# A change to a kernel

A Trainium2 kernel in raw Bass. Each change is traced through the code before it is run; then its result is given, and at the end why.

## The inputs

The reference program's inputs, by name, type and shape:

~~~text
x: float32 [100000, 128]
src: int32 [50000]
dst: int32 [50000]
edge_attr_10: float32 [50000, 10]
edge_weight: float32 [50000]
L0_gnn_W1_l: float32 [128, 128]
L0_gnn_b1_l: float32 [128]
L0_gnn_W1_r: float32 [128, 128]
L0_gnn_W2_l: float32 [128, 128]
L0_gnn_b2_l: float32 [128]
L0_gnn_W2_r: float32 [128, 128]
L1_gnn_Wl: float32 [4, 128, 128]
L1_gnn_Wr: float32 [4, 128, 128]
L1_gnn_b: float32 [4, 128]
L2_gnn_W0: float32 [128, 128]
L2_gnn_b0: float32 [128]
L2_gnn_W1: float32 [128, 128]
L2_gnn_b1: float32 [128]
L2_gnn_att: float32 [4, 32]
L2_gnn_scale: float32 [128]
L2_gnn_offset: float32 [128]
L3_gnn_Wq: float32 [128, 128]
L3_gnn_bq: float32 [128]
L3_gnn_Wk: float32 [128, 128]
L3_gnn_bk: float32 [128]
L3_gnn_Wv: float32 [128, 128]
L3_gnn_bv: float32 [128]
L3_gnn_We: float32 [128, 10]
L3_gnn_Wskip: float32 [128, 128]
L3_gnn_bskip: float32 [128]
L3_gnn_gamma: float32 [128]
L3_gnn_beta: float32 [128]
~~~

## The kernel

This version passes the check below. Parts that the changes do not touch are left out, as marked.

~~~python
from contextlib import ExitStack
import concourse.bass as bass
from concourse import mybir
F32 = mybir.dt.float32
I32 = mybir.dt.int32
U8 = mybir.dt.uint8
BF16 = mybir.dt.bfloat16
F16 = mybir.dt.float16
ALU = mybir.AluOpType
ACT = mybir.ActivationFunctionType
AX_X = mybir.AxisListType.X
P = 128
RPP = 4
GROUP = P * RPP
UNIT = 2 * GROUP
CPB = 4
BLOCK = P * CPB
BIG = 1e30
LN_EPS = 1e-5
LOW_BITS = 9
DIGITS = 1 << LOW_BITS
# ... lines 22 to 34 stand in the diff
    E = io["src"].shape[0]
    D = io["x"].shape[1]
    EDIM = io["edge_attr_10"].shape[1]
    HEADS, HDIM = io["L2_gnn_att"].shape
    assert D == P and HEADS * HDIM == D
    Stage.every = []
    UNITS = N // UNIT
    TAILP = (N - UNITS * UNIT - GROUP) // RPP
    assert UNITS * UNIT + GROUP + TAILP * RPP == N and 0 < TAILP <= P
    BLOCKS = -(-E // BLOCK)
# ... lines 45 to 48 left out
    RESTE = E - FULLB * BLOCK
    assert FULLB == BLOCKS - 1 and 1 < RESTE < BLOCK
    NOWHERE = 1 << 17
    assert N <= NOWHERE and NOWHERE >> LOW_BITS < DIGITS
# ... lines 53 to 59 stand in the diff
    v1 = [io["L1_gnn_Wr"][k] for k in range(4)]
    c1 = [io["L1_gnn_b"][k:k + 1, :] for k in range(4)]
    def row(v):
        return v.unsqueeze(0)
    ROUNDS = [
        (SAGE, "norm", x_in, None, node_a, io["L0_gnn_W1_l"], io["L0_gnn_W1_r"], row(io["L0_gnn_b1_l"])),
        (SAGE, "norm_ln", node_a, x_in, node_x, io["L0_gnn_W2_l"], io["L0_gnn_W2_r"], row(io["L0_gnn_b2_l"])),
        (SAGE, "relu", node_x, None, node_a, w1[0], v1[0], c1[0]),
        (SAGE, "relu", node_a, None, node_b, w1[1], v1[1], c1[1]),
        (SAGE, "relu", node_b, None, node_a, w1[2], v1[2], c1[2]),
        (SAGE, "relu_ln", node_a, node_x, node_b, w1[3], v1[3], c1[3]),
# ... lines 71 to 73 left out
    NR = len(ROUNDS)
# ... lines 75 to 79 left out
    all_dense = list(range(NR))
    all_store = list(range(NR + 1))
    tails = {k: [r for r in range(NR) if ROUNDS[r][1] == k] for k in ("norm", "norm_ln", "relu", "relu_ln", "gat", "tr")}
    norm_rounds = tails["norm"] + tails["norm_ln"]
# ... lines 84 to 89 stand in the diff
        def sb2(name, shape, dt=F32):
            return [sb(f"{name}{k}", shape, dt) for k in range(2)]
        def sem(name):
# ... lines 93 to 102 stand in the diff
        attr_dram = nc.dram_tensor("attr_dram", [EPAD, EDIM], F32).ap()
        ident = sb("ident", [P, P])
        score_ones = sb("score_ones", [P, P])
        head_mask = sb("head_mask", [P, P])
# ... lines 107 to 125 left out
        scale_bc, offset_bc = sb("scale_bc", [P, P]), sb("offset_bc", [P, P])
# ... lines 127 to 177 left out
        attr_t = sb2("attr_t", [EDIM, BLOCK])
        wt_bc = sb2("wt_bc", [P, BLOCK])
        start_neg = sb2("start_neg", [P, BLOCK + 1])
        logit_raw = sb2("logit_raw", [P, BLOCK])
        logit = sb2("logit", [P, BLOCK])
        gdst_t = prod = logit
        full_max = sb2("full_max", [P, BLOCK])
        msg = full_max
        expd = sb2("expd", [P, BLOCK])
        carry = sb2("carry", [P, 4])
# ... lines 188 to 194 stand in the diff
        small = sb("small", [P, 6, 2 * RPP])
        small2 = sb("small2", [P, 6, 2 * RPP])
        spark = sb("spark", [1, 2])
        st6, mv = sb("st6", [P, 2 * RPP, 6]), sb("mv", [P, 2 * RPP, 2])
        pe_bank = [ctx.enter_context(nc.psum_tensor(f"edge_bank{k}", [P, BLOCK], F32)) for k in range(4)]
        ht_bank = [ctx.enter_context(nc.psum_tensor(f"ht_bank{k}", [P, GROUP], F32)) for k in range(2)]
        o_bank = [ctx.enter_context(nc.psum_tensor(f"o_bank{k}", [P, GROUP], F32)) for k in range(2)]
        filled, loaded, prep, prep_pe, prep_act, prep_pool = (sem(n) for n in ("filled", "loaded", "prep", "prep_pe", "prep_act", "prep_pool"))
        zeroed, keep_out, keep_in, padded, tables_done = (sem(n) for n in ("zeroed", "keep_out", "keep_in", "padded", "tables_done"))
        key_ready = sem("key_ready")
        ends_in = sem("ends_in")
        keep_ready = sem("keep_ready")
        att_ready = sem("att_ready")
        last_start, first_start = sem("last_start"), sem("first_start")
        last_start_t, first_start_t = sem("last_start_t"), sem("first_start_t")
        tab_ready, tab_t = sem("tab_ready"), sem("tab_t")
        tab_used = sem("tab_used")
        sort_ready, sort_t, sort_used = sem("sort_ready"), sem("sort_t"), sem("sort_used")
        hot = sem("hot")
        counted = [sem(f"counted{k}") for k in range(CPB)]
        ranked, placed = sem("ranked"), sem("placed")
        slot_ready = [sem(f"slot_ready{q}") for q in range(2)]
        rec_out = [sem(f"rec_out{q}") for q in range(2)]
        rec_in = sem("rec_in")
        bn_var, bn_coef = sem("bn_var"), sem("bn_coef")
        pool_turn, sp_turn, dve_turn = sem("pool_turn"), sem("sp_turn"), sem("dve_turn")
        gidx_ready = Stage([sem(f"gidx_ready{q}") for q in range(2)], all_edges, PAIRS + 1)
# ... lines 222 to 247 left out
        mm_ready = unit_stage("mm_ready", all_store)
        sum_ready = unit_stage("sum_ready", all_dense)
        sq_ready = unit_stage("sq_ready", norm_rounds)
        ss_ready = unit_stage("ss_ready", norm_rounds)
        nrm_ready = both_stage("nrm_ready", norm_rounds)
        t1_ready = unit_stage("t1_ready", t1_rounds)
        t2_ready = unit_stage("t2_ready", ln_rounds)
        var_ready = both_stage("var_ready", ln_rounds)
        sd_ready = both_stage("sd_ready", ln_rounds)
        gvar_ready = both_stage("gvar_ready", tails["gat"])
# ... lines 258 to 266 stand in the diff
        scale_step = sem("scale_step")
        edge_steps = sem("edge_steps")
        unit_steps = sem("unit_steps")
        class Steps:
            def __init__(self, dve, semaphore, base, count, iteration, per=None):
                per = count if per is None else per
                self.dve, self.sem, self.value, self.n, self.count = dve, semaphore, base + iteration * per, 0, count
            def mark(self, instruction):
                instruction.then_inc(self.sem, 1)
                self.n += 1
            def wait(self):
                self.dve.wait_ge(self.sem, self.value + self.n)
            def done(self, instruction):
                self.mark(instruction)
                self.wait()
            def end(self):
# ... lines 283 to 288 stand in the diff
                p = width(u, s)
                return t[first:first + p * RPP].rearrange("(p j) f -> p (j f)", j=RPP)
            return unit_rows(t)[bass.ds(u, 1), s].rearrange("o p f -> (o p) f")
        def width(u, s):
            return TAILP if isinstance(u, int) and u == UNITS and s == 1 else P
        def flat(t, p=P):
            return t[0:p].rearrange("p j f -> p (j f)")
        def bc_rows(t, p):
            return t[0:p].unsqueeze(1).to_broadcast([p, RPP, P])
# ... lines 298 to 339 left out
        def _(sp):
            sp.wait_ge(filled, FILLS)
            dst, src = io["dst"], io["src"]
            def load(to, of):
                sp.dma_start(to, of).then_inc(loaded, 16)
# ... lines 345 to 391 left out
            for r in range(NR):
                kind, tail, h_of, res_of, _, _, _, _ = ROUNDS[r]
                if r > 0:
                    for s in range(2):
                        sp.wait_ge(stored[s], stored.at(r, 0))
                        sp.sem_inc(sp_turn, 1)
# ... lines 398 to 406 left out
                def load_weights(i, q, r=r):
                    sp.wait_ge(sums_ready[q], sums_ready.at(r, i))
                    sp.sem_inc(sp_turn, 1)
                    sp.dma_start(wt_bc[q][:], weight_v[bass.ds(i, 1), q].to_broadcast([P, BLOCK])).then_inc(extra_in[q], 16)
                def load_attr(i, r=r):
                    for q in range(2):
                        sp.wait_ge(at_ready[q], at_ready.at(r, i))
                        sp.sem_inc(sp_turn, 1)
                        sp.dma_start(attr[q][:], attr_v[bass.ds(i, 1), q].rearrange("o p k f -> (o p) k f")).then_inc(extra_in[q], 16)
                def before_units(i, r=r):
                    for q in range(2):
                        sp.wait_ge(scattered[q], scattered.at(r, i))
                    sp.sem_inc(sp_turn, 1)
                def load_h(u, r=r, h_of=h_of):
                    for s in range(2):
                        sp.wait_ge(htp_ready[s], htp_ready.at(r, u))
                        sp.sem_inc(sp_turn, 1)
                        sp.dma_start(flat(h_in[s], width(u, s)), group_dram(h_of, u, s)).then_inc(h_loaded[s], 16)
                def unit(u, r=r, res_of=res_of):
                    for s in range(2):
                        sp.wait_ge(sum_ready[s], sum_ready.at(r, u))
                        sp.sem_inc(sp_turn, 1)
                        sp.dma_start(flat(agg_in[s], width(u, s)), group_dram(agg[order(r)], u, s)).then_inc(agg_loaded[s], 16)
                    if res_of is not None:
                        for s in range(2):
                            sp.wait_ge(t2_ready[s], t2_ready.at(r, u))
                            sp.sem_inc(sp_turn, 1)
                            sp.dma_start(flat(res_in[s], width(u, s)), group_dram(res_of, u, s)).then_inc(res_loaded[s], 16)
# ... lines 435 to 444 left out
            for s in range(2):
                sp.wait_ge(stored[s], stored.at(r, 0))
                sp.sem_inc(sp_turn, 1)
            def out_unit(u, turn):
                for s in range(2):
                    sp.wait_ge(t2_ready[s], t2_ready.at(r, u))
                    sp.sem_inc(sp_turn, 1)
                    sp.dma_start(flat(agg_in[s], width(u, s)), group_dram(node_x, u, s)).then_inc(agg_loaded[s], 16)
# ... lines 453 to 458 left out
        def _(pool):
# ... lines 460 to 471 left out
            for n in range(2):
                with pool.Fori(0, PAIRS) as i:
                    for q in range(2):
                        pool.wait_ge(slot_ready[q], n * PAIRS + i + 2)
                        pool.sem_inc(pool_turn, 1)
# ... lines 477 to 481 left out
            for r in range(NR):
                kind, _, h_of, _, _, _, _, _ = ROUNDS[r]
                if r > 0:
                    for s in range(2):
                        pool.wait_ge(stored[s], stored.at(r, 0))
                def gathers(q, r=r, kind=kind, h_of=h_of):
                    for k in range(CPB):
                        pool.indirect_dma_start(gath[q][:, k, :], None, h_of,
                                                bass.IndirectOffsetOnAxis(g_idx[q][:, k:k + 1], 0)).then_inc(gathered[q], 16)
# ... lines 491 to 537 left out
        def _(pe):
# ... lines 539 to 548 left out
            def transposed(tables, semaphore):
                for t, bank in tables:
                    for k in range(CPB):
                        last = pe.transpose(bank[:, k * BLOCKS:(k + 1) * BLOCKS], t[:, k * P:(k + 1) * P],
# ... lines 553 to 558 left out
            for t in range(2):
# ... lines 560 to 565 left out
                for n in range(2):
# ... lines 567 to 574 left out
                    for m in range(2):
                        for first in range(0, width_n, P):
                            last = min(first + P, width_n)
# ... lines 578 to 612 left out
            for r in range(NR):
                kind, tail = ROUNDS[r][0:2]
                def sage_pair(i, r=r):
                    for q in range(2):
                        pe.wait_ge(gathered[q], gathered.at(r, i + 1))
                        pe.wait_ge(run_ready[q], run_ready.at(r, i))
                        for k in range(CPB):
                            last = pe.transpose(pe_bank[q][:, k * P:(k + 1) * P], gath[q][:, k, :], ident[:])
                        last.then_inc(gt_ready[q], 1)
                    for q in range(2):
                        pe.wait_ge(run_ready[q], run_ready.at(r, i + 1))
                        pe.wait_ge(y_ready[q], y_ready.at(r, i))
                        for k in range(CPB):
                            last = pe.matmul(pe_bank[2 + q][:, k * P:(k + 1) * P], run[q][:, k * P:(k + 1) * P],
                                             w_l[r][:], start=True, stop=True, skip_group_check=True)
                        last.then_inc(yp_ready[q], 1)
                def rows_out(i, q, r):
# ... lines 630 to 632 left out
                    for k in range(CPB):
                        last = pe.matmul(pe_bank[2 + q][:, k * HEADS:(k + 1) * HEADS], den[q][:, k * P:(k + 1) * P],
                                         head_pick[:], start=True, stop=True, skip_group_check=True)
                    last.then_inc(yp_ready[q], 1)
                def gat_front(i, q, r=r):
                    pe.wait_ge(gathered[q], gathered.at(r, i + 1))
                    pe.wait_ge(y_ready[q], y_ready.at(r, i))
                    for k in range(CPB):
                        last = pe.transpose(pe_bank[q][:, k * P:(k + 1) * P], gath[q][:, k, :], ident[:])
                    last.then_inc(gt_ready[q], 1)
# ... lines 643 to 645 left out
                def tr_front(i, q, r=r):
# ... lines 647 to 651 left out
                    for k in range(CPB):
                        last = pe.transpose(pe_bank[2 + q][:, k * P:(k + 1) * P], gath_d[q][:, k, :], ident[:])
                    last.then_inc(gt_ready[q], 1)
                    pe.wait_ge(extra_in[q], extra_in.at(r, i + 1))
                    pe.wait_ge(gts_ready[q], gts_ready.at(r, i + 1))
                    for k in range(CPB):
                        last = pe.transpose(pe_bank[q][0:EDIM, k * P:(k + 1) * P], attr[q][:, k, :], ident[:])
                    last.then_inc(at_ready[q], 1)
# ... lines 660 to 686 left out
                def front(u, r=r, tail=tail):
                    for s in range(2):
# ... lines 689 to 693 left out
                        for j in range(RPP):
                            last = pe.transpose(ht_bank[s][:, j * P:j * P + p], h_in[s][0:p, j, :], ident[0:p, 0:p])
                        last.then_inc(htp_ready[s], 1)
                    for s in range(2):
# ... lines 698 to 702 left out
                        for j in range(RPP):
                            last = pe.matmul(o_bank[s][0:p, j * P:(j + 1) * P], h_t[s][:, j, 0:p], w_r[r][:],
                                             start=False, stop=j == RPP - 1, skip_group_check=True)
                        last.then_inc(mm_ready[s], 1)
                def unit(u, r=r, tail=tail):
                    if not isinstance(u, int) or u + 1 <= UNITS:
                        front(u + 1)
                    if tail == "tr":
                        for s in range(2):
                            p = width(u, s)
                            pe.wait_ge(out_ready[s], out_ready.at(r, u + 1))
                            if not isinstance(u, int) or u + 1 <= UNITS:
                                pe.wait_ge(ht_ready[s], ht_ready.at(r, u + 2))
                            for j in range(RPP):
                                last = pe.transpose(ht_bank[s][:, j * P:j * P + p], h_out[s][0:p, j, :], ident[0:p, 0:p])
                            last.then_inc(hot_ready[s], 1)
# ... lines 719 to 728 left out
            def out_front(u):
                for s in range(2):
# ... lines 731 to 733 left out
                    for j in range(RPP):
                        last = pe.transpose(ht_bank[s][:, j * P:j * P + p], h_in[s][0:p, j, :], ident[0:p, 0:p])
                    last.then_inc(htp_ready[s], 1)
                for s in range(2):
                    p = width(u, s)
                    pe.wait_ge(ht_ready[s], ht_ready.at(r, u + 1))
                    pe.wait_ge(t2_ready[s], t2_ready.at(r, u))
                    for j in range(RPP):
                        last = pe.transpose(o_bank[s][0:p, j * P:(j + 1) * P], h_t[s][:, j, 0:p], ident[:])
                    last.then_inc(mm_ready[s], 1)
# ... lines 744 to 747 left out
        def _(act):
# ... lines 749 to 752 left out
            for to, bank, col in ([(w0_t, pe_bank[0], 0), (w_r[R_GAT], pe_bank[0], P), (wq_t, pe_bank[1], 0),
                                                 (wk_t, pe_bank[1], P), (wv_t, pe_bank[2], 0), (w_r[R_TR], pe_bank[2], P)]):
                act.wait_ge(prep_pe, 7)
                act.activation(to[:], bank[:, col:col + P], ACT.Copy).then_inc(prep_act, 1)
            act.activation(we_t[:], pe_bank[3][0:EDIM, 0:P], ACT.Copy).then_inc(prep_act, 1)
            act.wait_ge(prep_pe, 8)
            act.activation(w_att[:], o_bank[0][:, 0:P], ACT.Copy).then_inc(prep_act, 1)
            act.activation(cols[:, C_BATT:C_BATT + 1], o_bank[0][:, P:P + 1], ACT.Copy).then_inc(prep_act, 1)
# ... lines 761 to 766 stand in the diff
                        act.wait_ge(yp_ready[q], yp_ready.at(r, i + 1))
                        act.wait_ge(scattered[q], scattered.at(r, i))
                        for k in range(CPB):
                            last = act.activation(y_rows[q][:, k, :], pe_bank[2 + q][:, k * P:(k + 1) * P], ACT.Copy,
                                                  scale=inv[:, bass.ds(2 * i + q, 1), k])
                        last.then_inc(y_ready[q], 1)
                def start_marks(i, q, r):
                    act.wait_ge(shift_ready[q], shift_ready.at(r, i))
                    act.activation(start_neg[q][:, 0:BLOCK], keep[:, bass.ds((2 * i + q) * BLOCK, BLOCK)], ACT.Copy,
                                   scale=BIG, bias=-BIG).then_inc(neg_ready[q], 1)
# ... lines 777 to 780 left out
                def gat_front(i, q, r=r):
# ... lines 782 to 786 left out
                    act.activation(logit_raw[q][:], pe_bank[q][:], ACT.Identity,
                                   bias=cols[:, C_BATT:C_BATT + 1]).then_inc(raw_ready[q], 1)
# ... lines 789 to 794 left out
                def tr_keys(i, q, r=r):
# ... lines 796 to 799 left out
                    act.activation(logit_raw[q][:], pe_bank[q][:], ACT.Identity,
                                   bias=cols[:, C_BK:C_BK + 1]).then_inc(raw_ready[q], 1)
# ... lines 802 to 823 left out
                def store(u, s, r, h_to):
                    act.wait_ge(out_ready[s], out_ready.at(r, u + 1))
                    act.dma_start(group_dram(h_to, u, s), flat(h_out[s], width(u, s))).then_inc(stored[s], 16)
# ... lines 827 to 833 left out
                def unit(u, r=r, tail=tail, h_to=h_to):
# ... lines 835 to 837 left out
                    if tail in ("norm", "norm_ln"):
                        for s in range(2):
                            p = width(u, s)
                            act.wait_ge(sum_ready[s], sum_ready.at(r, u + 1))
                            act.activation(sq[s][0:p], total[s][0:p], ACT.Square).then_inc(sq_ready[s], 1)
                            if tail == "norm_ln":
                                act.activation(t1[s][0:p], total[s][0:p], ACT.Relu).then_inc(t1_ready[s], 1)
                    if tail in ("relu", "tr"):
                        for s in range(2):
                            p = width(u, s)
                            act.wait_ge(sum_ready[s], sum_ready.at(r, u + 1))
                            act.wait_ge(stored[s], stored.at(r, u))
                            if tail == "tr":
                                act.wait_ge(hot_ready[s], hot_ready.at(r, u))
                            act.activation(h_out[s][0:p], total[s][0:p], ACT.Relu).then_inc(out_ready[s], 1)
                    if tail == "gat":
                        for s in range(2):
                            p = width(u, s)
                            act.wait_ge(sum_ready[s], sum_ready.at(r, u + 1))
# ... lines 857 to 866 stand in the diff
                        for s in range(2):
                            p = width(u, s)
# ... lines 869 to 884 stand in the diff
                def normalised(u, s, r, of=t2, turn=0):
                    p = width(u, s)
                    act.wait_ge(rs_ready[0], rs_ready.at(r, u + 1))
                    act.wait_ge(stored[s], stored.at(r, u))
                    for j in range(RPP):
                        last = act.activation(h_out[s][0:p, j, :], of[s][0:p, j, :], ACT.Identity,
                                              scale=small2[0:p, 2 + 2 * turn, s * RPP + j:s * RPP + j + 1],
                                              bias=small2[0:p, 3 + 2 * turn, s * RPP + j:s * RPP + j + 1])
                    last.then_inc(out_ready[s], 1)
                def fetch(function, before):
                    act.wait_ge(fetched, before + 1)
# ... lines 896 to 902 left out
                if kind == GAT:
                    for q in range(2):
                        gat_front(0, q)
# ... lines 906 to 911 stand in the diff
            act.wait_ge(bn_coef, 1)
            def out_front(u):
                for s in range(2):
                    p = width(u, s)
                    act.wait_ge(htp_ready[s], htp_ready.at(r, u + 1))
                    act.wait_ge(mm_ready[s], mm_ready.at(r, u))
                    act.activation(h_t[s][:, :, 0:p], ht_bank[s][:].rearrange("p (j n) -> p j n", j=RPP)[:, :, 0:p],
                                   ACT.Identity, scale=bn_work[:, 4:5], bias=bn_work[:, 5:6]).then_inc(ht_ready[s], 1)
            def finished(u, turn):
# ... lines 921 to 933 left out
            for s in range(2):
                act.wait_ge(stored[s], stored.at(r, UNITS + 1))
        @block.vector
        def _(dve):
# ... lines 938 to 944 left out
            def done(instruction):
                instruction.then_inc(prep, 1)
                n[0] += 1
                dve.wait_ge(prep, n[0])
# ... lines 949 to 955 left out
                dve.memset(idx[q][:, BLOCKS:BLOCKS + 2, :], 0)
            dve.memset(before_f[:], float(NW + 1))
            dve.memset(after_f[:], float(NW))
# ... lines 959 to 964 stand in the diff
            done(dve.memset(carry_row[:], 0.0))
            dve.wait_ge(loaded, 16 * len(LOADS))
            done(dve.tensor_scalar(att_rep[:], head_mask[:], cols[:, C_ATT:C_ATT + 1], None, ALU.mult))
            dve.sem_inc(att_ready, 1)
            dve.wait_ge(prep_pool, 8)
            for part in range(3):
                done(dve.tensor_copy(b_low[:], b_rep[:]))
                done(dve.tensor_copy(b_wide[:], b_low[:]))
                if part == 0:
                    done(dve.tensor_scalar(b_parts[:], b_wide[:], ident[0:3, 0:1], None, ALU.mult))
# ... lines 975 to 983 left out
            def build_tables(t):
                dve.sem_inc(key_ready, 1)
# ... lines 986 to 991 left out
                dve.sem_inc(keep_ready, 1)
# ... lines 993 to 997 left out
                if t == 0:
# ... lines 999 to 1001 left out
                    dve.sem_inc(last_start, 1)
# ... lines 1003 to 1005 left out
                    dve.sem_inc(first_start, 1)
# ... lines 1007 to 1012 left out
                dve.sem_inc(tab_ready, 1)
# ... lines 1014 to 1023 left out
                dve.sem_inc(tab_used, 1)
            build_tables(0)
            for semaphore in (*counted, placed, *slot_ready):
                dve.sem_inc(semaphore, 1)
            for n_pass in range(2):
# ... lines 1029 to 1035 left out
                dve.sem_inc(sort_ready, 1)
# ... lines 1037 to 1040 left out
                dve.sem_inc(sort_used, 1)
# ... lines 1042 to 1053 left out
                def place_pair(i, final):
                    for q in range(2):
                        b = 2 * i + q
                        for k in range(CPB):
# ... lines 1058 to 1062 left out
                            dve.tensor_tensor_reduce(picked[:, 0:width_n], onehot[k][:, 0:width_n], pe_bank[2 + k % 2][:, 0:width_n],
                                                     1.0, 0.0, ALU.mult, ALU.add, place_f[:, k:k + 1]).then_inc(placed, 1)
# ... lines 1065 to 1084 left out
            for stage in Stage.every:
                for semaphore in stage.sems:
                    if stage.step == 1:
                        dve.sem_inc(semaphore, 1)
            dve.sem_inc(fetched, 1)
            dve.sem_inc(edge_steps, 1)
            dve.sem_inc(unit_steps, 1)
            dve.sem_inc(tables_done, 1)
            esteps, usteps = 1, 1
# ... lines 1094 to 1100 stand in the diff
                    dve.tensor_copy(g_idx[q][:], idx[order(r)][:, q, 0:2 * CPB]).then_inc(gidx_ready[q], 1)
                def next_gather(i, q, r):
                    dve.wait_ge(gathered[q], gathered.at(r, i + 1))
                    if ROUNDS[r][0] == TR:
                        dve.wait_ge(gathered_d[q], gathered_d.at(r, i + 1))
                    dve.tensor_copy(g_idx[q][:], idx[order(r)][:, bass.ds(2 * i + 2 + q, 1), 0:2 * CPB].rearrange("p o k -> p (o k)")
                                    ).then_inc(gidx_ready[q], 1)
                def next_scatter(i, q, r):
                    dve.wait_ge(scattered[q], scattered.at(r, i))
                    dve.tensor_copy(s_idx[q][:], idx[order(r)][:, bass.ds(2 * i + q, 1), 2 * CPB:3 * CPB].rearrange("p o k -> p (o k)")
# ... lines 1111 to 1113 left out
                def sage_pair(i, r=r):
                    for q in range(2):
# ... lines 1116 to 1119 left out
                        dve.tensor_tensor_scan(run[q][:], keep_of(i, q), pe_bank[q][:], run[1 - q][:, BLOCK - 1:BLOCK],
                                               ALU.mult, ALU.add).then_inc(run_ready[q], 1)
                        next_scatter(i, q, r)
                def maxima(i, q, r, st, logits):
                    before = 1 - q
# ... lines 1125 to 1133 left out
                def sums(i, q, r, st, values, bias_col, weighted_by):
                    before = 1 - q
# ... lines 1136 to 1148 left out
                    dve.tensor_tensor_scan(num[q][:], keep_of(i, q), msg[q][:], carry[q][:, 3:4], ALU.mult,
                                           ALU.add).then_inc(sums_ready[q], 1)
                def divided_rows(i, q, r, st):
# ... lines 1152 to 1155 left out
                    dve.tensor_tensor(y_rows[q][:].rearrange("p k (h d) -> p (k h) d", h=HEADS),
                                      pe_bank[q][:].rearrange("p (n d) -> p n d", d=HDIM),
                                      den_inv[q][:, 1].unsqueeze(2).to_broadcast([P, CPB * HEADS, HDIM]),
                                      ALU.mult).then_inc(y_ready[q], 1)
# ... lines 1160 to 1190 left out
                def tr_product(i, q, r=r):
                    dve.wait_ge(raw_ready[q], raw_ready.at(r, i + 1))
                    dve.scalar_tensor_tensor(prod[q][:], pe_bank[2 + q][:], cols[:, C_BQ:C_BQ + 1], logit_raw[q][:],
                                             ALU.add, ALU.mult).then_inc(prod_ready[q], 1)
# ... lines 1195 to 1204 left out
                def tr_pair(i, r=r, base=esteps, per=eper):
# ... lines 1206 to 1212 left out
                    if not (isinstance(i, int) and i == PAIRS - 1):
                        tr_product(i + 1, 0)
                    rows_done(i, 1, st)
                    st.end()
                def statistics(st, u, of, ready):
# ... lines 1218 to 1225 stand in the diff
                        p = width(u, s)
# ... lines 1227 to 1241 stand in the diff
                    for s in range(2):
                        p = width(u, s)
                        dve.wait_ge(mm_ready[s], mm_ready.at(r, u + 1))
                        dve.wait_ge(agg_loaded[s], agg_loaded.at(r, u + 1))
# ... lines 1246 to 1251 stand in the diff
                            dve.wait_ge(sq_ready[s], sq_ready.at(r, u + 1))
                            dve.tensor_reduce(small[0:p, 0, s * RPP:(s + 1) * RPP], sq[s][0:p], AX_X, ALU.add).then_inc(ss_ready[s], 1)
                        dve.wait_ge(nrm_ready[0], nrm_ready.at(r, u + 1))
                        st.done(dve.tensor_scalar(small[:, 2, :], small[:, 1, :], 1e-12, None, ALU.max))
                        st.done(dve.reciprocal(small[:, 5, :], small[:, 2, :]))
                        for s in range(2):
                            p = width(u, s)
                            if tail == "norm":
                                dve.wait_ge(stored[s], stored.at(r, u))
                                for j in range(RPP):
                                    last = dve.tensor_scalar(h_out[s][0:p, j, :], total[s][0:p, j, :], small[0:p, 5, s * RPP + j:s * RPP + j + 1],
                                                             0.0, ALU.mult, ALU.max)
                                last.then_inc(out_ready[s], 1)
                            else:
                                dve.wait_ge(t1_ready[s], t1_ready.at(r, u + 1))
# ... lines 1267 to 1273 stand in the diff
                        for s in range(2):
                            p = width(u, s)
# ... lines 1276 to 1287 stand in the diff
                        dve.scalar_tensor_tensor(small2[:, 0, :], mv[:, :, 0], -1.0, small[:, 2, :],
                                                 ALU.mult, ALU.mult).then_inc(grs_ready[0], 1)
                        for s in range(2):
                            p = width(u, s)
                            dve.wait_ge(res_loaded[s], res_loaded.at(r, u + 1))
                            st.mark(dve.tensor_tensor(res_in[s][0:p], res_in[s][0:p], bc_rows(offset_bc, p), ALU.add))
# ... lines 1294 to 1303 stand in the diff
                            g = 2 * u + s
                            dve.wait_ge(hot_ready[s], hot_ready.at(r, u + 1))
                            place = bn_stat[:, g, :] if isinstance(u, int) else bn_stat[:, bass.ds(g, 1), :].rearrange("p o c -> p (o c)")
                            dve.bn_stats(place, ht_bank[s][:].rearrange("p (j n) -> p j n", j=RPP)[:, :, 0:p]).then_inc(bn_ready[s], 1)
                    st.end()
                if kind == GAT:
                    gat_first()
# ... lines 1311 to 1316 stand in the diff
                dve.wait_ge(bn_ready[s], bn_ready.at(R_TR, UNITS + 1))
            done(dve.bn_aggr(bn_work[:, 0:2], bn_stat[:].rearrange("p g c -> p (g c)")))
            done(dve.tensor_scalar(bn_work[:, 2:3], bn_work[:, 1:2], 1e-5, None, ALU.add))
            dve.sem_inc(bn_var, 1)
            dve.wait_ge(prep_act, 10)
            done(dve.reciprocal(bn_work[:, 6:7], bn_work[:, 3:4]))
            done(dve.tensor_tensor(bn_work[:, 4:5], cols[:, C_GAMMA:C_GAMMA + 1], bn_work[:, 6:7], ALU.mult))
            done(dve.tensor_tensor(bn_work[:, 7:8], bn_work[:, 0:1], bn_work[:, 4:5], ALU.mult))
            done(dve.tensor_tensor(bn_work[:, 5:6], cols[:, C_BETA:C_BETA + 1], bn_work[:, 7:8], ALU.subtract))
            dve.sem_inc(bn_coef, 1)
            r = R_OUT
            oper = 2
            def out_scales(u, turn):
                scale = small2[:, 2 + 2 * turn, :]
                dve.wait_ge(sd_ready[0], sd_ready.at(r, u + 1))
                dve.reciprocal(scale, small[:, 4, :]).then_inc(scale_step, 1)
                dve.wait_ge(scale_step, u + 1)
                dve.scalar_tensor_tensor(small2[:, 3 + 2 * turn, :], mv[:, :, 0], -1.0, scale, ALU.mult, ALU.mult
                                         ).then_inc(rs_ready[0], 1)
            def out_unit(u, turn):
                st = Steps(dve, unit_steps, usteps, oper, u)
                of = (t2, total)[turn]
                for s in range(2):
                    p = width(u, s)
                    dve.wait_ge(mm_ready[s], mm_ready.at(r, u + 1))
                    dve.wait_ge(agg_loaded[s], agg_loaded.at(r, u + 1))
                    dve.wait_ge(out_ready[s], out_ready.at(r, u - 1))
                    dve.tensor_tensor(flat(of[s], p), o_bank[s][0:p, :], flat(agg_in[s], p), ALU.add).then_inc(t2_ready[s], 1)
                if not isinstance(u, int) or u > 0:
                    out_scales(u - 1, 1 - turn)
                def ready(s):
# ... lines 1348 to 1354 stand in the diff
            out_scales(UNITS, UNITS % 2)
_INS = ["x", "src", "dst", "edge_attr_10", "edge_weight", "L0_gnn_W1_l", "L0_gnn_b1_l", "L0_gnn_W1_r", "L0_gnn_W2_l",
        "L0_gnn_b2_l", "L0_gnn_W2_r", "L1_gnn_Wl", "L1_gnn_Wr", "L1_gnn_b", "L2_gnn_W0", "L2_gnn_b0", "L2_gnn_W1",
        "L2_gnn_b1", "L2_gnn_att", "L2_gnn_scale", "L2_gnn_offset", "L3_gnn_Wq", "L3_gnn_bq", "L3_gnn_Wk", "L3_gnn_bk",
        "L3_gnn_Wv", "L3_gnn_bv", "L3_gnn_We", "L3_gnn_Wskip", "L3_gnn_bskip", "L3_gnn_gamma", "L3_gnn_beta"]
def kernel(**inputs):
# ... lines 1361 to 1365 left out
    for name in _INS:
        a = _np.ascontiguousarray(inputs[name])
        arrays[f"in_{name}_dram"] = a
        io[name] = nc.dram_tensor(f"in_{name}_dram", a.shape, mybir.dt.from_np(a.dtype), kind="ExternalInput").ap()
# ... lines 1370 to 1373 left out
~~~

## The check

Each version is built for the chip and then run in the instruction-level simulator with its race detector on. The run must end, and the outputs must be finite and agree with the reference within bounds. A version can fail by a data race, a semaphore race, a deadlock, NaN or inf, wrong values, a read of memory that it has not written, or a refusal by the build. The simulator fills memory that was never written with NaN and refuses most reads of bytes that still belong to an earlier tile.

## Change 1, to the kernel above

~~~diff
--- before.py
+++ after.py
@@ -22,13 +22,13 @@
 REC = 4
 class Stage:
     every = []
-    def __init__(self, sems, rounds, per_round, step=1):
-        self.sems, self.rounds, self.per_round, self.step = sems, rounds, per_round, step
+    def __init__(self, sems, rounds, per_round, step=1, longer=()):
+        self.sems, self.rounds, self.per_round, self.step, self.longer = sems, rounds, per_round, step, longer
         Stage.every.append(self)
     def __getitem__(self, slot):
         return self.sems[slot]
     def at(self, r, n):
-        before = len([x for x in self.rounds if x < r]) * self.per_round
+        before = len([x for x in self.rounds if x < r]) * self.per_round + len([x for x in self.longer if x < r])
         return (n + before) * self.step + (self.step == 1)
 def gnn_kernel(nc, io, out):
     N = io["x"].shape[0]
@@ -53,7 +53,11 @@
     WIDTHS = [DIGITS, (NOWHERE >> LOW_BITS) + 8]
     SHIFT = UNIT.bit_length() - 1
     SAGE, GAT, TR = "sage", "gat", "tr"
-    dram = {n: nc.dram_tensor(n, [N, D], F32).ap() for n in ("node_a", "node_b", "node_x", "agg0", "agg1")}
+    SLOTS = 128
+    assert UNITS + 1 < SLOTS
+    roomy = {n: nc.dram_tensor(n, [SLOTS * UNIT, D], F32).ap() for n in ("node_a", "node_b", "node_x")}
+    dram = {n: roomy[n][0:N] for n in roomy}
+    dram.update({n: nc.dram_tensor(n, [N, D], F32).ap() for n in ("agg0", "agg1")})
     x_in, node_a, node_b, node_x = io["x"], dram["node_a"], dram["node_b"], dram["node_x"]
     agg = [dram["agg0"], dram["agg1"]]
     w1 = [io["L1_gnn_Wl"][k] for k in range(4)]
@@ -84,6 +88,8 @@
     t1_rounds = tails["norm_ln"] + tails["gat"]
     ln_rounds = sorted(tails["norm_ln"] + tails["relu_ln"] + tails["gat"] + [R_OUT])
     res_rounds = sorted(tails["norm_ln"] + tails["relu_ln"] + tails["gat"])
+    BEHIND = ("norm_ln", "relu_ln", "gat")
+    behind_rounds = sorted(r for k in BEHIND for r in tails[k])
     with ExitStack() as ctx:
         def sb(name, shape, dt=F32):
             return ctx.enter_context(nc.sbuf_tensor(name, shape, dt))
@@ -93,10 +99,10 @@
             return ctx.enter_context(nc.semaphore(name))
         def edge_stage(name, rounds, step=1):
             return Stage([sem(f"{name}{k}") for k in range(2)], rounds, PAIRS, step)
-        def both_stage(name, rounds):
-            return Stage([sem(name)], rounds, UNITS + 1)
-        def unit_stage(name, rounds, step=1):
-            return Stage([sem(f"{name}{k}") for k in range(2)], rounds, UNITS + 1, step)
+        def both_stage(name, rounds, longer=()):
+            return Stage([sem(name)], rounds, UNITS + 1, 1, longer)
+        def unit_stage(name, rounds, step=1, longer=()):
+            return Stage([sem(f"{name}{k}") for k in range(2)], rounds, UNITS + 1, step, longer)
         keep_dram = [nc.dram_tensor(f"keep_dram{t}", [EPAD], U8).ap() for t in range(2)]
         weight_dram = nc.dram_tensor("weight_dram", [EPAD], F32).ap()
         rec_dram = [nc.dram_tensor(f"rec_dram{t}", [EPAD, REC], F32).ap() for t in range(2)]
@@ -188,7 +194,8 @@
         den_inv = sb2("den_inv", [P, 2, CPB * HEADS])
         h_in, agg_in, res_in = sb2("h_in", [P, RPP, P]), sb2("agg_in", [P, RPP, P]), sb2("res_in", [P, RPP, P])
         h_t = sb2("h_t", [P, RPP, P])
-        total, t2 = sb2("total", [P, RPP, P]), sb2("t2", [P, RPP, P])
+        total, t2_both = sb2("total", [P, RPP, P]), sb2("t2", [P, 2, RPP, P])
+        t2 = [t[:, 0] for t in t2_both]
         t1, sq = ([zeros[:, (2 * n + k) * GROUP:(2 * n + k + 1) * GROUP].rearrange("p (j f) -> p j f", j=RPP)
                    for k in range(2)] for n in range(2))
         h_out = sb2("h_out", [P, RPP, P])
@@ -258,9 +265,10 @@
         gsd_ready = both_stage("gsd_ready", tails["gat"])
         grs_ready = both_stage("grs_ready", tails["gat"])
         gln_ready = unit_stage("gln_ready", tails["gat"])
-        rs_ready = both_stage("rs_ready", ln_rounds)
-        out_ready = unit_stage("out_ready", all_store)
-        stored = unit_stage("stored", all_store, 16)
+        rs_ready = both_stage("rs_ready", ln_rounds, behind_rounds)
+        rcp_ready = both_stage("rcp_ready", behind_rounds, behind_rounds)
+        out_ready = unit_stage("out_ready", all_store, 1, behind_rounds)
+        stored = unit_stage("stored", all_store, 16, behind_rounds)
         hot_ready = unit_stage("hot_ready", [R_TR])
         bn_ready = unit_stage("bn_ready", [R_TR])
         fetched = sem("fetched")
@@ -283,6 +291,15 @@
                 assert self.n == self.count
         def unit_rows(t):
             return t[0:UNITS * UNIT].rearrange("(u h p j) f -> u h p (j f)", h=2, p=P, j=RPP)
+        def t2_at(s, p, u, j=None):
+            if isinstance(u, int):
+                t = t2_both[s][0:p, u & 1]
+            else:
+                t = t2_both[s][0:p, bass.ds(u & 1, 1)].rearrange("p o j f -> p (o j) f")
+            return t if j is None else t[:, j, :]
+        def slot_dram(t, u, s):
+            every = t.rearrange("(u h p j) f -> u h p (j f)", h=2, p=P, j=RPP)
+            return every[bass.ds((u + (SLOTS - 1)) & (SLOTS - 1), 1), s].rearrange("o p f -> (o p) f")
         def group_dram(t, u, s):
             if isinstance(u, int):
                 first = u * UNIT + s * GROUP
@@ -761,6 +778,7 @@
             act.wait_ge(tables_done, 1)
             for r in range(NR):
                 kind, tail, _, _, h_to, _, _, _ = ROUNDS[r]
+                h_to_roomy = roomy[{0: "node_a", 1: "node_x", 5: "node_b", 6: "node_x"}.get(r, "node_a")]
                 act.wait_ge(keep_in, 16 * len([x for x in keep_loads if x <= r]))
                 def sage_pair(i, r=r):
                     for q in range(2):
@@ -857,10 +875,14 @@
                             act.activation(t1[s][0:p], total[s][0:p], ACT.Relu).then_inc(t1_ready[s], 1)
                     if ahead and tail == "gat":
                         front(u + 1)
+                    if tail in BEHIND:
+                        finish(u, 0)
                     if tail in ("norm", "norm_ln"):
                         for s in range(2):
                             act.wait_ge(ss_ready[s], ss_ready.at(r, u + 1))
                         act.activation(small[:, 1, :], small[:, 0, :], ACT.Sqrt).then_inc(nrm_ready[0], 1)
+                    if tail in ("norm_ln", "relu_ln"):
+                        finish(u, 1)
                     if tail == "gat":
                         act.wait_ge(gvar_ready[0], gvar_ready.at(r, u + 1))
                         act.activation(small[:, 1, :], small[:, 0, :], ACT.Sqrt).then_inc(gsd_ready[0], 1)
@@ -869,16 +891,28 @@
                             act.wait_ge(grs_ready[0], grs_ready.at(r, u + 1))
                             act.wait_ge(out_ready[s], out_ready.at(r, u))
                             for j in range(RPP):
-                                last = act.activation(t2[s][0:p, j, :], t1[s][0:p, j, :], ACT.Identity,
+                                last = act.activation(t2_at(s, p, u, j), t1[s][0:p, j, :], ACT.Identity,
                                                       scale=small[0:p, 2, s * RPP + j:s * RPP + j + 1],
                                                       bias=small2[0:p, 0, s * RPP + j:s * RPP + j + 1])
                             last.then_inc(gln_ready[s], 1)
-                    if tail in ("norm_ln", "relu_ln", "gat"):
+                        finish(u, 1)
+                    if tail in BEHIND:
                         roots(u, r)
-                        for s in range(2):
-                            normalised(u, s, r)
+                        return
                     for s in range(2):
                         store(u, s, r, h_to)
+                def finish(e, s, r=r, h_to=h_to, h_to_roomy=h_to_roomy):
+                    p = width(e - 1, s) if isinstance(e, int) else P
+                    act.wait_ge(rs_ready[0], rs_ready.at(r, e + 1))
+                    act.wait_ge(stored[s], stored.at(r, e))
+                    for j in range(RPP):
+                        last = act.activation(h_out[s][0:p, j, :], t2_at(s, p, e + 1, j), ACT.Identity,
+                                              scale=small2[0:p, 2, s * RPP + j:s * RPP + j + 1],
+                                              bias=small2[0:p, 3, s * RPP + j:s * RPP + j + 1])
+                    last.then_inc(out_ready[s], 1)
+                    act.wait_ge(out_ready[s], out_ready.at(r, e + 1))
+                    to = group_dram(h_to, e - 1, s) if isinstance(e, int) else slot_dram(h_to_roomy, e, s)
+                    act.dma_start(to, flat(h_out[s], p)).then_inc(stored[s], 16)
                 def roots(u, r):
                     act.wait_ge(var_ready[0], var_ready.at(r, u + 1))
                     act.activation(small[:, 4, :], small[:, 3, :], ACT.Sqrt).then_inc(sd_ready[0], 1)
@@ -906,6 +940,9 @@
                     exponentials(0, 0, r)
                 front(0)
                 schedule(act, r, {SAGE: sage_pair, GAT: gat_pair, TR: tr_pair}[kind], lambda i: None, unit)
+                if tail in BEHIND:
+                    for s in range(2):
+                        finish(UNITS + 1, s)
             act.wait_ge(bn_var, 1)
             act.activation(bn_work[:, 3:4], bn_work[:, 2:3], ACT.Sqrt).then_inc(prep_act, 1)
             r = R_OUT
@@ -959,6 +996,8 @@
             dve.memset(all_ones[:], 1.0)
             dve.memset(no_ones[:], 0.0)
             dve.memset(spark[:], 0.0)
+            for t in (*t2_both, small, small2, mv):
+                dve.memset(t[:], 0.0)
             dve.memset(carry[0][:], 0.0)
             dve.memset(carry[1][:], 0.0)
             dve.memset(rec_t[:], 0.0)
@@ -1094,7 +1133,7 @@
             for r in range(NR):
                 kind, tail = ROUNDS[r][0:2]
                 eper = {SAGE: 0, GAT: 2 * 8, TR: 2 * 6}[kind]
-                uper = {"norm": 2, "norm_ln": 5, "relu": 0, "relu_ln": 3, "gat": 3 + 4 + 3, "tr": 0}[tail]
+                uper = {"norm": 2, "norm_ln": 4, "relu": 0, "relu_ln": 2, "gat": 3 + 4 + 2, "tr": 0}[tail]
                 dve.wait_ge(keep_in, 16 * len([x for x in keep_loads if x <= r]))
                 for q in range(2):
                     dve.wait_ge(gathered[q], gathered.at(r, 0))
@@ -1218,8 +1257,9 @@
                     for s in range(2):
                         p = width(u, s)
                         ready(s)
+                        dve.sem_inc(dve_turn, 1)
                         for j in range(RPP):
-                            last = dve.bn_stats(st6[0:p, s * RPP + j, :], of[s][0:p, j, :])
+                            last = dve.bn_stats(st6[0:p, s * RPP + j, :], of(s, p, j))
                     st.done(last)
                     dve.sem_inc(dve_turn, 1)
                     for s in range(2):
@@ -1227,15 +1267,20 @@
                         for j in range(RPP):
                             last = dve.bn_aggr(mv[0:p, s * RPP + j, :], st6[0:p, s * RPP + j, :])
                     st.done(last)
-                def layer_norm(st, u, r, of=t2, turn=0):
+                def second_statistics(st, u, r):
                     def ready(s):
                         dve.wait_ge(t2_ready[s], t2_ready.at(r, u + 1))
-                    statistics(st, u, of, ready)
+                        if s == 0:
+                            dve.wait_ge(rs_ready[0], rs_ready.at(r, u + 1))
+                    statistics(st, u, lambda s, p, j: t2_at(s, p, u, j), ready)
                     dve.tensor_scalar(small[:, 3, :], mv[:, :, 1], LN_EPS, None, ALU.add).then_inc(var_ready[0], 1)
-                    scale = small2[:, 2 + 2 * turn, :]
-                    dve.wait_ge(sd_ready[0], sd_ready.at(r, u + 1))
-                    st.done(dve.reciprocal(scale, small[:, 4, :]))
-                    dve.scalar_tensor_tensor(small2[:, 3 + 2 * turn, :], mv[:, :, 0], -1.0, scale,
+                def scales(e, r=r):
+                    dve.wait_ge(sd_ready[0], sd_ready.at(r, e))
+                    for s in range(2):
+                        dve.wait_ge(out_ready[s], out_ready.at(r, e))
+                    dve.reciprocal(small2[:, 2, :], small[:, 4, :]).then_inc(rcp_ready[0], 1)
+                    dve.wait_ge(rcp_ready[0], rcp_ready.at(r, e + 1))
+                    dve.scalar_tensor_tensor(small2[:, 3, :], mv[:, :, 0], -1.0, small2[:, 2, :],
                                              ALU.mult, ALU.mult).then_inc(rs_ready[0], 1)
                 def unit(u, r=r, tail=tail, base=usteps, per=uper):
                     st = Steps(dve, unit_steps, base, per, u)
@@ -1246,6 +1291,8 @@
                         if r not in ln_rounds:
                             dve.wait_ge(out_ready[s], out_ready.at(r, u))
                         dve.tensor_tensor(flat(total[s], p), o_bank[s][0:p, :], flat(agg_in[s], p), ALU.add).then_inc(sum_ready[s], 1)
+                    if tail in BEHIND:
+                        scales(u)
                     if tail in ("norm", "norm_ln"):
                         for s in range(2):
                             p = width(u, s)
@@ -1267,7 +1314,7 @@
                                 dve.wait_ge(res_loaded[s], res_loaded.at(r, u + 1))
                                 dve.wait_ge(out_ready[s], out_ready.at(r, u))
                                 for j in range(RPP):
-                                    last = dve.scalar_tensor_tensor(t2[s][0:p, j, :], t1[s][0:p, j, :], small[0:p, 5, s * RPP + j:s * RPP + j + 1],
+                                    last = dve.scalar_tensor_tensor(t2_at(s, p, u, j), t1[s][0:p, j, :], small[0:p, 5, s * RPP + j:s * RPP + j + 1],
                                                                     res_in[s][0:p, j, :], ALU.mult, ALU.add)
                                 last.then_inc(t2_ready[s], 1)
                     if tail == "relu_ln":
@@ -1276,12 +1323,12 @@
                             dve.wait_ge(res_loaded[s], res_loaded.at(r, u + 1))
                             dve.wait_ge(sum_ready[s], sum_ready.at(r, u + 1))
                             dve.wait_ge(out_ready[s], out_ready.at(r, u))
-                            dve.scalar_tensor_tensor(flat(t2[s], p), flat(total[s], p), 0.0, flat(res_in[s], p), ALU.max,
+                            dve.scalar_tensor_tensor(t2_at(s, p, u), total[s][0:p], 0.0, res_in[s][0:p], ALU.max,
                                                      ALU.add).then_inc(t2_ready[s], 1)
                     if tail == "gat":
                         def ready(s):
                             dve.wait_ge(t1_ready[s], t1_ready.at(r, u + 1))
-                        statistics(st, u, t1, ready)
+                        statistics(st, u, lambda s, p, j: t1[s][0:p, j, :], ready)
                         dve.tensor_scalar(small[:, 0, :], mv[:, :, 1], 1e-9, None, ALU.add).then_inc(gvar_ready[0], 1)
                         dve.wait_ge(gsd_ready[0], gsd_ready.at(r, u + 1))
                         st.done(dve.reciprocal(small[:, 2, :], small[:, 1, :]))
@@ -1294,10 +1341,10 @@
                         for s in range(2):
                             p = width(u, s)
                             dve.wait_ge(gln_ready[s], gln_ready.at(r, u + 1))
-                            st.done(dve.tensor_tensor(t2[s][0:p], t2[s][0:p], bc_rows(scale_bc, p), ALU.mult))
-                            dve.tensor_tensor(t2[s][0:p], t2[s][0:p], res_in[s][0:p], ALU.add).then_inc(t2_ready[s], 1)
-                    if tail in ("norm_ln", "relu_ln", "gat"):
-                        layer_norm(st, u, r)
+                            st.done(dve.tensor_tensor(t2_at(s, p, u), t2_at(s, p, u), bc_rows(scale_bc, p), ALU.mult))
+                            dve.tensor_tensor(t2_at(s, p, u), t2_at(s, p, u), res_in[s][0:p], ALU.add).then_inc(t2_ready[s], 1)
+                    if tail in BEHIND:
+                        second_statistics(st, u, r)
                     if tail == "tr":
                         for s in range(2):
                             p = width(u, s)
@@ -1311,6 +1358,8 @@
                 if kind == TR:
                     tr_first()
                 schedule(dve, r, {SAGE: sage_pair, GAT: gat_pair, TR: tr_pair}[kind], lambda i: None, unit)
+                if tail in BEHIND:
+                    scales(UNITS + 1)
                 esteps += eper * PAIRS
                 usteps += uper * (UNITS + 1)
             for s in range(2):
@@ -1348,7 +1397,7 @@
                     dve.wait_ge(t2_ready[s], t2_ready.at(r, u + 1))
                     if s == 0 and (not isinstance(u, int) or u > 0):
                         dve.wait_ge(rs_ready[0], rs_ready.at(r, u))
-                statistics(st, u, of, ready)
+                statistics(st, u, lambda s, p, j: of[s][0:p, j, :], ready)
                 dve.tensor_scalar(small[:, 3, :], mv[:, :, 1], LN_EPS, None, ALU.add).then_inc(var_ready[0], 1)
                 st.end()
             out_units(dve, out_unit)
~~~

### Trace

1. The diff in order.
- `Stage` takes `longer`; `at` adds one per earlier round in it.
- `node_a`, `node_b`, `node_x` become the first N rows of `[128 * UNIT, D]` tensors; `BEHIND` names norm_ln, relu_ln and gat.
- The stage helpers pass `longer` on. `t2` becomes slot 0 of `t2_both [P, 2, RPP, P]`.
- `rs_ready`, `out_ready` and `stored` gain `longer`; `rcp_ready` is new.
- `t2_at` picks slot `u & 1`; `slot_dram` picks DRAM slot `(u + 127) & 127`.
- ACT gets `finish(e, s)`, which normalises and stores unit e-1, with a final `finish(UNITS + 1, s)`.
- DVE memsets `t2_both`, `small`, `small2` and `mv` to 0.
- `uper` becomes 4, 2 and 9; `statistics` takes a callable and one more `sem_inc`.
- `layer_norm` splits into `second_statistics` and `scales(e)`, with a last `scales(UNITS + 1)`.
- The output round passes a lambda.

2. Are the step counts right? `statistics` has two `st.done`. norm_ln adds two (`ALU.max`, reciprocal), which gives 4. relu_ln gives 2. For gat the first statistics plus one reciprocal give 3, two marks and two dones give 4, and the second statistics give 2: 9. `scales` uses no `st`. They agree with `uper`.

3. Are the longer stages counted right? In a behind round `scales` runs for e = 0..UNITS+1, so `rcp_ready` and `rs_ready` rise UNITS+2 times. `finish` runs over the same range, so `out_ready` and `stored` also rise UNITS+2 times. `per_round` is UNITS+1 and `longer` adds the one. `scales(e)` waits `rcp_ready.at(r, e + 1)`, which its own increment completes. The final `stored.at(r, UNITS + 1)` belongs to R_OUT, which is not a behind round. Counts close.

4. Can ACT and DVE block each other? Take norm_ln. DVE unit u does the sum, then `scales(u)`, which waits `sd_ready.at(r, u)` (roots of u-1) and `out_ready.at(r, u)` (finish 0..u-1). ACT issued both in unit u-1. ACT unit u does the squares, then `finish(u, 0)`, waiting `rs_ready.at(r, u + 1)` from `scales(u)`, which needs no later ACT work. Then comes `nrm_ready`, then `finish(u, 1)`. DVE writes t2 under `out_ready.at(r, u)`, which needs only finish u-1. `roots(u)` waits `var_ready.at(r, u + 1)` from `second_statistics`, which waits only for t2 and `rs_ready.at(r, u + 1)`. For gat, `finish(u, 0)` precedes the gvar wait and `finish(u, 1)` follows gln; the inputs of both are from earlier work. No cycle in the printed lines.

5. Are the two t2 slots protected? Unit u=2 writes slot 0. The last reader of slot 0 holding unit 0 is `finish(1)`, which reads `t2_at(s, p, e + 1)`, slot 0. The writer waits `out_ready.at(r, 2)`, that is finish 0 and 1. For gat the ACT writer carries the same wait. At e = UNITS+1 the slot is `(UNITS + 2) & 1`, the parity of UNITS, and `width(UNITS, s)` gives TAILP on s=1. Closed.

6. Are `small2` rows 2 and 3, `mv` and `small` row 4 protected? `scales(u)` waits `out_ready.at(r, u)` on both s, so `finish(u-1)` has read the old coefficients. `mv` is rewritten by `second_statistics` after `rs_ready.at(r, u + 1)`, the increment of the instruction that reads `mv`. `small` row 4 is rewritten by `roots(u)` after `var_ready`, which DVE raises after `scales(u)` has completed. Ordered.

7. Does the store go to the right rows? For a loop unit u=1, `slot_dram` gives slot 0, rows 0..1023; for u=0 it gives slot 127, rows 130048 up. `assert UNITS + 1 < SLOTS` keeps that beyond N. The integer e = UNITS uses `group_dram(h_to, UNITS - 1, s)`. Rounds 1 and 5 map to node_x and node_b, agreeing with `ROUNDS`; the gat row and the schedule's peeling are left out.

8. What does the first trip e=0 of the first behind round compute? That round is r=1, norm_ln. `sd_ready.at(1, 0)` is 1, met by the initial `sem_inc`. Then `dve.reciprocal(small2[:, 2, :], small[:, 4, :])` runs. Who has written `small` row 4? Among the printed writers: the memset to 0.0, and `roots`, which runs in behind rounds and in the output round, and so not before r=1. Round 0 is "norm" and writes rows 0, 1, 2 and 5. The other printed writers of row 3 or 4 belong to later rounds. So the input is exactly 0.0 and the reciprocal is inf in every partition and column.

9. Does anything limit it? The next instruction forms `mv[:, :, 0] * -1.0 * small2[:, 2, :]`. Round 0 computes no statistics, so `mv` is the memset 0; -0 times inf is NaN in `small2` row 3. `finish(0, s)` then computes `func(scale * in + bias)`, as the Trainium skill's ScalarE page states for ACTIVATE: 0 times inf plus NaN, so `h_out` is NaN, and it is stored. With a loop index it lands in slot 127. No printed line skips e=0 or replaces the zero with a positive value. The zero memset avoids the unwritten fill, but not the division by zero.

10. Does this NaN reach an output? Slot 127 lies beyond the N rows that are gathered or loaded. `finish(1)` rewrites `h_out`, and `scales(1)` rewrites `small2` from a true sd. In rounds 5 and 6, row 4 and `mv` hold finite leftovers. So the node data stay finite; the NaN appears on the way only, in SBUF and in a spare slot.

11. Are the remaining operands legal? The views `t2_at` give `[p, RPP, P]` against `total[s][0:p]` and `res_in[s][0:p]`, the same shape. Every step runs along the free dimension, as the Trainium skill's SBUF page asks. The bit-and on a loop index is not settled by the printed lines.

12. The ordering and counts hold on every place traced. What is certain on any schedule is the first `scales(0)` of round 1: 1/0 gives inf and then NaN, which the check names even on the way. The only doubt is whether values confined to a spare slot are tolerated. The forecast is a failure on NaN or inf.

Verdict before the run: it produces NaN or inf (chance of passing: 30 in 100).

### Result

The version produced NaN or inf.

~~~text
NonfiniteError: small2 has 1024 nonfinite elements, 100%
~~~

## Trying a fix

Steps 8 and 9 found it: the 1024 nonfinite elements of `small2` are 128 partitions times the 8 columns of row 2, the reciprocal of zeroed `small` row 4. A positive start value is needed; filling `small` with 1.0 supplies it without a second overlapping memset.

~~~diff
--- before.py
+++ after.py
@@ -997,5 +997,6 @@
             dve.memset(no_ones[:], 0.0)
             dve.memset(spark[:], 0.0)
-            for t in (*t2_both, small, small2, mv):
+            dve.memset(small[:], 1.0)
+            for t in (*t2_both, small2, mv):
                 dve.memset(t[:], 0.0)
             dve.memset(carry[0][:], 0.0)
~~~

The first `scales(0)` now takes 1/1, and row 3 becomes a zero, so `finish(0, s)` stores finite zeros in the spare slot. Later behind rounds start from positive roots. No semaphore count or size changes, and the memset stands where the old one stood. The remaining risk is a race or an addressing fault in the delayed stores, which the early stop in round 1 may have hidden. Chance of passing: 80 in 100.

The patched version passed the check.

The pass confirms that 1.0 as the start value of `small` removes the nonfinite values, and that the delayed stores hid no second fault the simulator reports; the patched version was not run on a chip. The patch cures the fault and adds no wait. It gives up nothing of the change: the throwaway trip e = 0 and its spare slot remain. Filling only row 4 of `small` with 1.0 and its other rows with 0.0 would give the first reciprocal the same input; that form was not run.

## Why change 1 failed

The rule comes from the message and the code: a nonfinite value that a later VectorE instruction reads as float32, as the next instruction reads `small2` row 2 here, stops the run, even on a trip whose result is thrown away. Before the change, `layer_norm` waited `sd_ready.at(r, u + 1)`, so its reciprocal always followed a real square root.

By the code, `slot_dram` sends loop e = 0 to slot 127, beyond the N rows, and e = 1 overwrites `h_out` and `small2`. So by the printed code the results on a chip should be unharmed, and the patch changes only values that are thrown away; neither version was run on a chip.

The trace in hindsight. Steps 8 and 9 decided it, and their arithmetic recounts correctly; the message shows only `small2`, so the run does not show the NaN in `h_out`. The result settles step 12's doubt: values bound for a spare slot are not tolerated.

Step 6 is false where it says "`mv` is rewritten by `second_statistics`" as the rewrite to order: in the gat round the first `statistics` rewrites `mv` earlier, and its `ready` waits only `t1_ready`. The patched version keeps that and passed the simulator.

Step 11's bit-and on a loop index built and ran. Steps 7 and 10 rest partly on the left-out peeling and gat row; step 7 says so.

To carry over. When a stage is moved one iteration behind, compute its first trip with the initial fill: a zero memset that feeds a reciprocal gives inf, and this check objects even if the result goes to a spare slot.
